# A change to a kernel

A Trainium2 kernel in raw Bass. Each change is traced through the code before it is run; then its result is given, and at the end why.

## The inputs

The reference program's inputs, by name, type and shape:

~~~text
x: float32 [16, 128, 256]
pos_BxS: int32 [16, 128]
cond_2048: float32 [16, 256]
L0_cond_ln1_w: float32 [256]
L0_cond_ln1_tw: float32 [256, 256]
L0_cond_ln2_w: float32 [256]
L0_cond_ln2_tw: float32 [256, 256]
L0_cond_Wq: float32 [256, 256]
L0_cond_Wk: float32 [32, 256]
L0_cond_Wv: float32 [32, 256]
L0_cond_Wo: float32 [256, 256]
L0_cond_Wg: float32 [1024, 256]
L0_cond_Wu: float32 [1024, 256]
L0_cond_Wd: float32 [256, 1024]
~~~

## The kernel

This version passes the check below. Parts that the changes do not touch are left out, as marked.

~~~python
from contextlib import ExitStack
import numpy as np
import concourse.bass as bass
from concourse import mybir
from concourse.alu_op_type import AluOpType as ALU
ACT = mybir.ActivationFunctionType
AX = mybir.AxisListType
F32, F32R, I32 = mybir.dt.float32, mybir.dt.float32r, mybir.dt.int32
F16, BF16 = mybir.dt.float16, mybir.dt.bfloat16
P = 128
B, S, HID = 16, 128, 256
NQ, HD, INTER = 8, 32, 1024
HALF = HD // 2
EPS = 1e-6
ROPE_BASE = 10000.0
C = HID // P
QKV = (NQ + 2) * HD
G = B // 2
TOK = 2 * S
J = INTER // P
NPAIR = J // 2
HH = NQ // 2
VW = 3 * HD + 1
SCALE = float(HD) ** -0.5
LOG_P = 12 * float(np.log(2.0))
TWO_PI = 2 * np.pi
PI_A = 6.28125
PI_B = float(np.round((TWO_PI - PI_A) * 2.0**20) / 2.0**20)
PI_C = float(np.float32(TWO_PI - PI_A - PI_B))
TRIG_STEPS = 12
W_HIGH = ((0, 1, 2), (3, 4), (5, 6), (7,), (8, 9), (10,), (11,))
W_POOL = ((0, 1, 2), (3, 4))
W_DVE = ((), (5, 6), (7,), (8,), (9,), (10, 11))
TAIL = 4
PIECES = (((0, 0, 0, 2, 1, 2, 4), (2, 1, 1, 1, 1, 1, 4)), ((2, 1, 1, 1, 1, 2, 5), (2, 1, 1, 1, 1, 1, 4)))
ROUND = 1.5 * 2.0**23
PI_MAX = float(np.nextafter(np.float32(np.pi), np.float32(0)))
def layer_kernel(nc, x, xT, pos, inv_freq, ident, condT, tw, ln_w, wqkv, wo, wgu, wd, out):
    with ExitStack() as ctx:
        def sb(name, shape, dt=F32):
            return ctx.enter_context(nc.sbuf_tensor(name, shape, dt))
        def bank(name):
            return ctx.enter_context(nc.psum_tensor(name, [P, 512], F32))
        def sem(name):
            return ctx.enter_context(nc.semaphore(name))
        bank_a = bank("bank_a")
        bank_b = bank("bank_b")
        half_ps = [bank("half0_ps"), bank("half1_ps")]
        mlp_ps = ctx.enter_context(nc.psum_tensor("mlp_ps", [P, 4, 2, TOK], F32))
# ... lines 50 to 53 left out
        tw_sb = sb("tw_sb", [P, 2, C, HID])
        lnw_sb = sb("lnw_sb", [P, 2, C])
        wqkv_sb, wqkv_hi, wqkv_lo = sb("wqkv_sb", [P, C, QKV]), sb("wqkv_hi", [P, C, QKV], F32R), sb("wqkv_lo", [P, C, QKV], F32R)
        wo_sb, wo_hi, wo_lo = sb("wo_sb", [P, C, HID]), sb("wo_hi", [P, C, HID], F32R), sb("wo_lo", [P, C, HID], F32R)
        wgu_sb, wgu_hi, wgu_lo = sb("wgu_sb", [P, C, 2, INTER]), sb("wgu_hi", [P, C, 2, INTER], F32R), sb("wgu_lo", [P, C, 2, INTER], F32R)
        wd_sb, wd_hi, wd_lo = sb("wd_sb", [P, J, HID]), sb("wd_hi", [P, J, HID], F32R), sb("wd_lo", [P, J, HID], F32R)
        ada = sb("ada", [P, 2, C, B])
        cos_t, sin_t = sb("cos_t", [P, B, HD]), sb("sin_t", [P, B, HD])
        minus_half, eps, zeros = sb("minus_half", [P, 1]), sb("eps", [P, 1]), sb("zeros", [P, HD])
        x_sb = sb("x_sb", [P, B, HID])
        xT_sb = sb("xT_sb", [P, B, C, S])
        junk1, junk2 = sb("junk1", [P, HID]), sb("junk2", [P, HID])
        ms1, var1, rstd1 = sb("ms1", [P, 2]), sb("var1", [P, 2]), sb("rstd1", [P, 2])
        ms2, var2, rstd2 = sb("ms2", [P, 2]), sb("var2", [P, 2]), sb("rstd2", [P, 2])
        h_hi, h_lo = sb("h_hi", [P, 2, C, S], F32R), sb("h_lo", [P, 2, C, S], F32R)
        qkv = sb("qkv", [P, NQ + 2, HD])
        rope_c, rope_s, roped = sb("rope_c", [P, NQ + 1, HD]), sb("rope_s", [P, NQ + 1, HD]), sb("roped", [P, NQ + 1, HD])
        q_hl = sb("q_hl", [P, NQ, 2, HD], F32R)
        k_hl = sb("k_hl", [P, 2, 4, HD], F32R)
# ... lines 73 to 78 left out
        turns, angle = trig[:, 0], trig[:, 1]
        ang = junk2[:].rearrange("p (b f) -> p b f", f=HALF)
# ... lines 81 to 88 left out
        ld_xT, ld_x, ld_cond, ld_wqkv, ld_rope, ld_ident = (
            sem(n) for n in ("ld_xT", "ld_x", "ld_cond", "ld_wqkv", "ld_rope", "ld_ident"))
        ld_wo, ld_wgu, ld_wd, stored = sem("ld_wo"), sem("ld_wgu"), sem("ld_wd"), sem("stored")
        ada_mm, ada_done, consts_set, zeros_set, ones_set, trig_step, table_done = (
            sem(n) for n in ("ada_mm", "ada_done", "consts_set", "zeros_set", "ones_set", "trig_step", "table_done"))
        qkv_w_hi, qkv_w_lo, o_w_hi, o_w_lo, mlp_w_hi, mlp_w_lo_pool, mlp_w_lo_dve = (
            sem(n) for n in ("qkv_w_hi", "qkv_w_lo", "o_w_hi", "o_w_lo", "mlp_w_hi", "mlp_w_lo_pool", "mlp_w_lo_dve"))
# ... lines 96 to 110 left out
        def wait(engine, semaphore, count):
            if semaphore in primed:
                engine.wait_ge(semaphore, count + 1)
            elif not (isinstance(count, int) and count <= 0):
                engine.wait_ge(semaphore, count)
        def pick(t):
            return bass.ds(t, 1)
        def schedule(engine, part):
            part(0, None, None, True)
            part(1, 0, None, True)
            with engine.Fori(2, G - 1) as g:
                part(g, g - 1, g - 2, True)
            part(G - 1, G - 2, G - 3, False)
            part(None, G - 1, G - 2, False)
# ... lines 125 to 129 left out
            def load_group(g):
                sp.dma_start(xT_sb[:, bass.ds(2 * g, 2)], xT[:, bass.ds(2 * g, 2)]).then_inc(ld_xT, 16)
                sp.dma_start(x_sb[:, bass.ds(2 * g, 2)], x[:, bass.ds(2 * g, 2)]).then_inc(ld_x, 16)
# ... lines 133 to 150 left out
        def _(pool):
# ... lines 152 to 155 left out
            def rstd1_of(t, s):
                wait(pool, sq1_done, t + 1)
                wait(pool, qkv_done, t - 1)
                nc.gpsimd.tensor_tensor(var1[:, s:s + 1], ms1[:, s:s + 1], eps[:], ALU.add).then_inc(var1_done, 1)
                wait(pool, var1_done, t + 1)
                nc.gpsimd.tensor_tensor(rstd1[:, s:s + 1], var1[:, s:s + 1], minus_half[:], ALU.pow).then_inc(rstd1_done, 1)
            def split_v(t):
                v = qkv[:, NQ + 1, :]
                wait(pool, qkv_done, t + 1)
                wait(pool, ctx_mm, 2 * t)
                nc.gpsimd.tensor_tensor(v_parts[:, 0:HD], v, zeros[:], ALU.add).then_inc(v_step, 1)
                wait(pool, v_step, 3 * t + 1)
                nc.gpsimd.tensor_tensor(v_rest[:], v, v_parts[:, 0:HD], ALU.subtract).then_inc(v_step, 1)
                wait(pool, v_step, 3 * t + 2)
                nc.gpsimd.tensor_tensor(v_parts[:, HD:2 * HD], v_rest[:], zeros[:], ALU.add).then_inc(v_step, 1)
                wait(pool, v_step, 3 * t + 3)
                nc.gpsimd.tensor_tensor(v_parts[:, 2 * HD:3 * HD], v_rest[:], v_parts[:, HD:2 * HD],
                                        ALU.subtract).then_inc(v_done, 1)
            def rope_sum(t):
                wait(pool, rope_step, 3 * t + 2)
                wait(pool, q_hi_done, t)
                wait(pool, k_hi_done, t)
                nc.gpsimd.tensor_tensor(roped[:], rope_c[:], rope_s[:], ALU.add).then_inc(rope_step, 1)
            def qk_low(t):
                wait(pool, q_hi_done, t + 1)
                nc.gpsimd.tensor_tensor(q_hl[:, :, 1], roped[:, 0:NQ], q_hl[:, :, 0].bitcast(F32), ALU.subtract).then_inc(q_lo_done, 1)
                wait(pool, k_hi_done, t + 1)
                nc.gpsimd.tensor_tensor(k_hl[:, 1], roped[:, NQ:NQ + 1].broadcast_to([P, 4, HD]), k_hl[:, 0].bitcast(F32),
                                        ALU.subtract).then_inc(k_lo_done, 1)
            def rstd2_of(t, s):
                wait(pool, sq2_done, t + 1)
                wait(pool, x2n_done, t - 1)
                nc.gpsimd.tensor_tensor(var2[:, s:s + 1], ms2[:, s:s + 1], eps[:], ALU.add).then_inc(var2_done, 1)
                wait(pool, var2_done, t + 1)
                nc.gpsimd.tensor_tensor(rstd2[:, s:s + 1], var2[:, s:s + 1], minus_half[:], ALU.pow).then_inc(rstd2_done, 1)
            def low_of_pair(m, q):
                wait(pool, m_hi_done, NPAIR * m + q + 1)
                nc.gpsimd.tensor_tensor(m_lo[:, 2 * q:2 * q + 2], act_m[:, q % 2], m_hi[:, 2 * q:2 * q + 2].bitcast(F32),
                                        ALU.subtract).then_inc(m_lo_done, 1)
            def weight_low(pieces):
                for i in pieces:
                    wide, hi, lo = mlp_w[i]
                    pool.wait_ge(mlp_w_hi, i + 1)
                    nc.gpsimd.tensor_tensor(lo, wide, hi.bitcast(F32), ALU.subtract).then_inc(mlp_w_lo_pool, 1)
            def part(g, m, tail, more):
                if g is None:
                    for q in range(NPAIR):
                        low_of_pair(m, q)
                    return
                for s in range(2):
                    t = 2 * g + s
                    if more or s == 0:
                        qk_low(t + 1)
                    if m is None and s == 0:
                        weight_low(W_POOL[1])
                    if m is not None and s == 1:
                        low_of_pair(m, 1)
                    if more:
                        rstd1_of(t + 2, s)
                    if more or s == 0:
                        split_v(t + 1)
                    if m is not None and s == 1:
                        low_of_pair(m, 2)
                    rstd2_of(t, s)
                    if m is not None and s == 0:
                        low_of_pair(m, 0)
                    if m is not None and s == 1:
                        low_of_pair(m, 3)
                    if more:
                        rope_sum(t + 2)
            pool.wait_ge(consts_set, 3)
            rstd1_of(0, 0)
            rstd1_of(1, 1)
# ... lines 229 to 235 left out
        def _(act):
            act.dma_start(pos_sb[:], pos).then_inc(ld_rope, 16)
            act.dma_start(freq_sb[:], inv_freq).then_inc(ld_rope, 16)
            act.dma_start(lnw_sb[:], ln_w).then_inc(ld_cond, 16)
            act.dma_start(wqkv_sb[:], wqkv).then_inc(ld_wqkv, 16)
            act.dma_start(wo_sb[:], wo).then_inc(ld_wo, 16)
            def square1(t, s, loaded):
                wait(act, ld_x, 16 * loaded)
                wait(act, sq1_done, t)
                wait(act, rstd1_done, t - 1)
                nc.scalar.activation(junk1[:], x_sb[:, pick(t)], ACT.Square, scale=HID ** -0.5,
                                     accum_out=ms1[:, s:s + 1]).then_inc(sq1_done, 1)
            def norm1_high(t, s, loaded):
                wait(act, ld_xT, 16 * loaded)
                wait(act, ada_done, 1)
                wait(act, qkv_mm, t - 1)
                for c in range(C):
                    hi = nc.scalar.activation(h_hi[:, s, c], xT_sb[:, pick(t), c], ACT.Copy, scale=ada[:, 0, c, pick(t)])
                hi.then_inc(h_hi_done, 1)
            def qkv_out(t, s):
                wait(act, qkv_mm, t + 1)
                wait(act, rstd1_done, t + 1)
                wait(act, rope_step, 3 * t)
                wait(act, v_done, t)
                nc.scalar.activation(qkv[:], bank_a[:, 0:QKV].rearrange("p (h d) -> p h d", d=HD), ACT.Copy,
                                     scale=rstd1[:, s:s + 1]).then_inc(qkv_done, 1)
            def qk_high(t):
                wait(act, rope_step, 3 * t + 3)
                wait(act, q_turned, t)
                nc.scalar.activation(q_hl[:, :, 0], roped[:, 0:NQ], ACT.Copy).then_inc(q_hi_done, 1)
                wait(act, k_turned, t)
                nc.scalar.activation(k_hl[:, 0], roped[:, NQ:NQ + 1].broadcast_to([P, 4, HD]), ACT.Copy).then_inc(k_hi_done, 1)
            def k_out(t):
                wait(act, k_turned, t + 1)
                wait(act, scores_mm, 2 * t)
                for i in range(2):
                    rows = slice(64 * i, 64 * i + 64)
                    k = nc.scalar.activation(k_bd[rows, :, i], bank_a[rows, 0:2 * S].rearrange("p (l t) -> p l t", l=2), ACT.Copy)
                k.then_inc(k_ready, 1)
            def q_out(t):
                wait(act, q_turned, t + 1)
                nc.scalar.activation(q_st[:], bank_b[:].rearrange("p (h t) -> p h t", t=S), ACT.Copy).then_inc(q_ready, 1)
            def exps(t, i):
                wait(act, shift_done, 2 * t + i + 1)
                wait(act, p_turned, 2 * (t - 1) + i + 1)
                for h in range(HH * i, HH * i + HH):
                    e = nc.scalar.activation(probs[:, h], half_ps[i][:, (h % HH) * S:(h % HH + 1) * S], ACT.Exp,
                                             scale=SCALE, bias=shift[:, h:h + 1])
                e.then_inc(exp_done, 1)
            def p_high(t, i):
                wait(act, p_turned, 2 * t + i + 1)
                wait(act, ctx_mm, 2 * (t - 1) + i + 1)
                nc.scalar.activation(pT_hi[:, HH * i:HH * i + HH], (bank_b, bank_a)[i][:].rearrange("p (h t) -> p h t", t=S),
                                     ACT.Copy).then_inc(p_hi_done, 1)
            def c_high(t):
                wait(act, c_turned, t + 1)
                wait(act, wo_mm, t)
                nc.scalar.activation(cT_hi[:], bank_a[:, 0:HID].rearrange("p (c t) -> p c t", t=S), ACT.Copy).then_inc(c_hi_done, 1)
            def square2(t, s):
                wait(act, x2_done, t + 1)
                wait(act, sq2_done, t)
                wait(act, rstd2_done, t - 1)
                nc.scalar.activation(junk2[:], x_sb[:, pick(t)], ACT.Square, scale=HID ** -0.5,
                                     accum_out=ms2[:, s:s + 1]).then_inc(sq2_done, 1)
            def norm2_high(t):
                wait(act, x2_turned, t + 1)
                for c in range(C):
                    hi = nc.scalar.activation(h2_hi[:, pick(t), c], mlp_ps[:, 3, 0, c * S:(c + 1) * S].unsqueeze(1), ACT.Copy,
                                              scale=ada[:, 1, c, pick(t)])
                hi.then_inc(h2_hi_done, 1)
            def weight_high(pieces):
                for i in pieces:
                    wide, hi, lo = mlp_w[i]
                    act.wait_ge(*((ld_wgu, 16) if i < len(halves) else (ld_wd, 16)))
                    nc.scalar.activation(hi, wide, ACT.Copy).then_inc(mlp_w_hi, 1)
            def tanh_of_pair(m, q):
                wait(act, gu_mm, NPAIR * m + q + 1)
                wait(act, gate_done, NPAIR * m + q)
                k = 2 * (q % 2)
                nc.scalar.activation(th, mlp_ps[:, k:k + 2, 0], ACT.Tanh, scale=0.5).then_inc(tanh_done, 1)
            def high_of_pair(m, q):
                wait(act, m_done, NPAIR * m + q + 1)
                wait(act, down_mm, 2 * m)
                nc.scalar.activation(m_hi[:, 2 * q:2 * q + 2], act_m[:, q % 2], ACT.Copy).then_inc(m_hi_done, 1)
            def part(g, m, tail, more):
                if g is None:
                    norm2_high(B - 1)
                    for q in range(NPAIR):
                        tanh_of_pair(m, q)
                        high_of_pair(m, q)
                    return
                for s in range(2):
                    t = 2 * g + s
                    mid = more or s == 0
                    p_high(t, 0)
                    p_high(t, 1)
                    if mid:
                        qk_high(t + 1)
                    if not (isinstance(t, int) and t == 0):
                        norm2_high(t - 1)
                    if m is not None and s == 1:
                        high_of_pair(m, 1)
                    if more:
                        square1(t + 2, s, g + 2)
                    if m is None:
                        weight_high(W_HIGH[1 + 3 * s])
                    if mid:
                        k_out(t + 1)
                        q_out(t + 1)
                    if m is not None and s == 1:
                        tanh_of_pair(m, 2)
                    c_high(t)
                    if more:
                        norm1_high(t + 2, s, g + 2)
                    if m is None:
                        weight_high(W_HIGH[2 + 3 * s])
                    if m is not None and s == 1:
                        high_of_pair(m, 2)
                    if mid:
                        exps(t + 1, 0)
                    if m is not None and s == 1:
                        tanh_of_pair(m, 3)
                    square2(t, s)
                    if m is not None and s == 0:
                        tanh_of_pair(m, 0)
                    if more:
                        qkv_out(t + 2, s)
                    if mid:
                        exps(t + 1, 1)
                    if m is None:
                        weight_high(W_HIGH[3 + 3 * s])
                    if m is not None and s == 0:
                        high_of_pair(m, 0)
                        tanh_of_pair(m, 1)
                    if m is not None and s == 1:
                        high_of_pair(m, 3)
            act.wait_ge(ld_wqkv, 16)
            nc.scalar.activation(wqkv_hi[:], wqkv_sb[:], ACT.Copy).then_inc(qkv_w_hi, 1)
            square1(0, 0, 1)
            norm1_high(0, 0, 1)
            square1(1, 1, 1)
            norm1_high(1, 1, 1)
            act.wait_ge(trig_step, TRIG_STEPS)
            for i, sign in ((0, -1.0), (1, 1.0)):
                nc.scalar.activation(sin_t[:, :, i * HALF:(i + 1) * HALF], angle[:, 0], ACT.Sin, scale=sign)
                table = nc.scalar.activation(cos_t[:, :, i * HALF:(i + 1) * HALF], angle[:, 1], ACT.Sin)
            table.then_inc(table_done, 1)
            qkv_out(0, 0)
            act.wait_ge(ld_wo, 16)
            nc.scalar.activation(wo_hi[:], wo_sb[:], ACT.Copy).then_inc(o_w_hi, 1)
            qk_high(0)
            act.wait_ge(zeros_set, 1)
            k_out(0)
            q_out(0)
            weight_high(W_HIGH[0])
            exps(0, 0)
            exps(0, 1)
            qkv_out(1, 1)
            schedule(act, part)
        @block.tensor
        def _(pe):
            def three_passes(out_ap, a_hi, a_lo, b_hi, b_lo, first, last):
                nc.tensor.matmul(out_ap, a_hi, b_hi, start=first, stop=False)
                nc.tensor.matmul(out_ap, a_hi, b_lo, start=False, stop=False)
                return nc.tensor.matmul(out_ap, a_lo, b_hi, start=False, stop=last)
            def project_qkv(t, s):
                wait(pe, h_lo_done, t + 1)
                wait(pe, c_lo_done, t - 1)
                for c in range(C):
                    mm = three_passes(bank_a[:, 0:QKV], h_hi[:, s, c], h_lo[:, s, c], wqkv_hi[:, c], wqkv_lo[:, c],
                                      c == 0, c == C - 1)
                mm.then_inc(qkv_mm, 1)
            def turn_qk(t):
                wait(pe, k_lo_done, t + 1)
                wait(pe, p_lo_done, 2 * t)
                for i in range(2):
                    mm = nc.tensor.transpose(bank_a[:, i * S:(i + 1) * S],
                                             k_hl[:, i].rearrange("p r d -> p (r d)").bitcast(F32), ident_sb[:])
                mm.then_inc(k_turned, 1)
                for i in range(NQ // 2):
                    mm = nc.tensor.transpose(bank_b[:, i * S:(i + 1) * S],
                                             q_hl[:, 2 * i:2 * i + 2].rearrange("p h l d -> p (h l d)").bitcast(F32),
                                             ident_sb[:])
                mm.then_inc(q_turned, 1)
            def scores(t):
                wait(pe, k_ready, t + 1)
                wait(pe, q_ready, t + 1)
                for i in range(2):
                    wait(pe, ctx_done, 2 * (t - 1) + i + 1)
                    for a in range(2):
                        for l in range(2):
                            mm = nc.tensor.matmul(half_ps[i][:, a * 2 * S:(a + 1) * 2 * S], q_st[:, 2 * i + a],
                                                  k_bd[:, l].rearrange("p h t -> p (h t)"), start=(l == 0), stop=(l == 1))
                    mm.then_inc(scores_mm, 1)
            def turn_probs(t, last):
                for i in range(2):
                    wait(pe, exp_done, 2 * t + i + 1)
                    if i == 0:
                        wait(pe, x2_done, t)
                    elif not last:
                        wait(pe, qkv_done, t + 2)
                    for h in range(HH):
                        mm = nc.tensor.transpose((bank_b, bank_a)[i][:, h * S:(h + 1) * S], probs[:, HH * i + h], ident_sb[:])
                    mm.then_inc(p_turned, 1)
            def context(t):
                wait(pe, v_done, t + 1)
                for i in range(2):
                    wait(pe, p_lo_done, 2 * t + i + 1)
                    for h in range(HH):
                        for k, part_of_p in enumerate((pT_hi, pT_lo)):
                            mm = nc.tensor.matmul(half_ps[i][:, h * VW:(h + 1) * VW], part_of_p[:, HH * i + h], v_parts[:],
                                                  start=(k == 0), stop=(k == 1))
                    mm.then_inc(ctx_mm, 1)
            def turn_context(t, mid):
                wait(pe, ctx_done, 2 * t + 2)
                if mid:
                    wait(pe, k_ready, t + 2)
                for c in range(C):
                    mm = nc.tensor.transpose(bank_a[:, c * S:(c + 1) * S],
                                             ctx_n[:, HH * c:HH * c + HH].rearrange("p h d -> p (h d)"), ident_sb[:])
                mm.then_inc(c_turned, 1)
            def project_out(t, mid):
                wait(pe, c_lo_done, t + 1)
                if mid:
                    wait(pe, q_ready, t + 2)
                for c in range(C):
                    mm = three_passes(bank_b[:, 0:HID], cT_hi[:, c], cT_lo[:, c], wo_hi[:, c], wo_lo[:, c], c == 0, c == C - 1)
                mm.then_inc(wo_mm, 1)
            def turn_x2(t, s, pairs):
                wait(pe, x2n_done, t + 1)
                if pairs is not None:
                    wait(pe, m_done, pairs)
                for c in range(C):
                    mm = nc.tensor.transpose(mlp_ps[:, 3, 0, c * S:(c + 1) * S], x2n[:, s, c * P:(c + 1) * P], ident_sb[:])
                mm.then_inc(x2_turned, 1)
            def mlp_piece(m, i, turned):
                if i < 2 * J:
                    j, which = divmod(i, 2)
                    q = j // 2
                    if i == 0:
                        wait(pe, h2_lo_done, 2 * m + 2)
                        wait(pe, y_done, 2 * m - 1)
                    elif i == 2:
                        wait(pe, y_done, 2 * m)
                    elif i % 4 == 0:
                        wait(pe, m_done, NPAIR * m + q - 1)
                    if i == 14 and turned:
                        wait(pe, h2_lo_done, 2 * m + 3)
                    ps = mlp_ps[:, 2 * (q % 2) + j % 2, which].rearrange("p (b t) -> p b t", t=S)
                    for c in range(C):
                        cols = slice(j * P, (j + 1) * P)
                        mm = three_passes(ps, wgu_hi[:, c, which, cols], wgu_lo[:, c, which, cols],
                                          h2_hi[:, bass.ds(2 * m, 2), c], h2_lo[:, bass.ds(2 * m, 2), c], c == 0, c == C - 1)
                    if i % 4 == 3:
                        mm.then_inc(gu_mm, 1)
                else:
                    s, k = ((0, 0), (0, 1), (0, 2), (1, 0), (1, 1), (0, 3), (1, 2), (1, 3))[i - 2 * J]
                    if s == 0 and k == 0:
                        wait(pe, m_done, NPAIR * m + 3)
                    if s == 0:
                        wait(pe, m_lo_done, NPAIR * m + k + 1)
                    for j in (2 * k, 2 * k + 1):
                        tokens = slice(s * S, (s + 1) * S)
                        mm = three_passes(mlp_ps[:, s, 0], m_hi[:, j, tokens], m_lo[:, j, tokens],
                                          wd_hi[:, j], wd_lo[:, j], j == 0, j == J - 1)
                    if k == 3:
                        mm.then_inc(down_mm, 1)
            def part(g, m, tail, more):
                pieces = [(tail, i) for i in range(24 - TAIL, 24) if tail is not None]
                pieces += [(m, i) for i in range(24 if g is None else 24 - TAIL) if m is not None]
                pieces = iter(pieces)
                counts = PIECES[tail is not None]
                def mlp(n):
                    for _ in range(n):
                        which = next(pieces, None)
                        if which is not None:
                            mlp_piece(*which, g is not None)
                if g is None:
                    mlp(2)
                    turn_x2(B - 1, 1, NPAIR * (tail + 1))
                    mlp(26)
                    return
                for s in range(2):
                    n = iter(counts[s])
                    t = 2 * g + s
                    mid = more or s == 0
                    turn_probs(t, not mid)
                    mlp(next(n))
                    if s == 1:
                        turn_x2(t - 1, 0, None if m is None else NPAIR * m + 2)
                    elif not (isinstance(t, int) and t == 0):
                        turn_x2(t - 1, 1, None if tail is None else NPAIR * (tail + 1))
                    context(t)
                    mlp(next(n))
                    if mid:
                        turn_qk(t + 1)
                    mlp(next(n))
                    turn_context(t, mid)
                    mlp(next(n))
                    if mid:
                        scores(t + 1)
                    if m is None and s == 0:
                        pe.wait_ge(o_w_lo, 1)
                    mlp(next(n))
                    project_out(t, mid)
                    mlp(next(n))
                    if more:
                        project_qkv(t + 2, s)
                    mlp(next(n))
                if m is None:
                    pe.wait_ge(mlp_w_lo_pool, sum(map(len, W_POOL)))
                    pe.wait_ge(mlp_w_lo_dve, sum(map(len, W_DVE)))
            pe.wait_ge(ld_cond, 48)
            for n in range(2):
                for c in range(C):
                    for k in range(C):
                        mm = nc.tensor.matmul(half_ps[0][:, (C * n + c) * B:(C * n + c + 1) * B], tw_sb[:, n, k, c * P:(c + 1) * P],
                                              cond_sb[:, k], start=(k == 0), stop=(k == C - 1))
            mm.then_inc(ada_mm, 1)
            pe.wait_ge(qkv_w_lo, 1)
            project_qkv(0, 0)
            pe.wait_ge(ld_ident, 16)
            turn_qk(0)
            scores(0)
            project_qkv(1, 1)
            schedule(pe, part)
        @block.vector
        def _(dve):
            def norm1_low(t, s):
                wait(dve, h_hi_done, t + 1)
                for c in range(C):
                    lo = nc.vector.scalar_tensor_tensor(h_lo[:, s, c], xT_sb[:, pick(t), c].rearrange("p o t -> p (o t)"),
                                                        ada[:, 0, c, pick(t)], h_hi[:, s, c].bitcast(F32), ALU.mult, ALU.subtract)
                lo.then_inc(h_lo_done, 1)
            def rope(t):
                wait(dve, qkv_done, t + 1)
                wait(dve, rope_step, 3 * t)
                nc.vector.tensor_tensor(rope_c[:], qkv[:, 0:NQ + 1], cos_t[:, pick(t)].broadcast_to([P, NQ + 1, HD]),
                                        ALU.mult).then_inc(rope_step, 1)
                for i in range(2):
                    here, there = slice(i * HALF, (i + 1) * HALF), slice((1 - i) * HALF, (2 - i) * HALF)
                    sw = nc.vector.tensor_tensor(rope_s[:, :, here], qkv[:, 0:NQ + 1, there],
                                                 sin_t[:, pick(t), here].broadcast_to([P, NQ + 1, HALF]), ALU.mult)
                sw.then_inc(rope_step, 1)
            def row_max(t, i):
                half = slice(HH * i, HH * i + HH)
                wait(dve, scores_mm, 2 * t + i + 1)
                wait(dve, exp_done, 2 * (t - 1) + i + 1)
                nc.vector.tensor_reduce(smax[:, half], half_ps[i][:].rearrange("p (h t) -> p h t", t=S), AX.X, ALU.max).then_inc(max_done, 1)
                wait(dve, max_done, 2 * t + i + 1)
                nc.vector.tensor_scalar(shift[:, half], smax[:, half], -SCALE, LOG_P, ALU.mult, ALU.add).then_inc(shift_done, 1)
            def p_low(t, i):
                half = slice(HH * i, HH * i + HH)
                wait(dve, p_hi_done, 2 * t + i + 1)
                nc.vector.tensor_tensor(pT_lo[:, half], (bank_b, bank_a)[i][:].rearrange("p (h t) -> p h t", t=S), pT_hi[:, half],
                                        ALU.subtract).then_inc(p_lo_done, 1)
            def context_sums(t, i):
                half = slice(HH * i, HH * i + HH)
                heads_ps = half_ps[i][:, 0:HH * VW].rearrange("p (h w) -> p h w", w=VW)
                wait(dve, ctx_mm, 2 * t + i + 1)
                nc.vector.reciprocal(rden[:, half].unsqueeze(2), heads_ps[:, :, 3 * HD:VW]).then_inc(rden_done, 1)
                nc.vector.tensor_reduce(ctx_sum[:, half], heads_ps[:, :, 0:3 * HD].rearrange("p h (k d) -> p h d k", k=3), AX.X,
                                        ALU.add).then_inc(ctx_summed, 1)
            def normalise(t, i):
                half = slice(HH * i, HH * i + HH)
                wait(dve, rden_done, 2 * t + i + 1)
                wait(dve, ctx_summed, 2 * t + i + 1)
                wait(dve, c_turned, t)
                nc.vector.tensor_tensor(ctx_n[:, half], ctx_sum[:, half], rden[:, half].unsqueeze(2).broadcast_to([P, HH, HD]),
                                        ALU.mult).then_inc(ctx_done, 1)
            def c_low(t):
                wait(dve, c_hi_done, t + 1)
                nc.vector.tensor_tensor(cT_lo[:], bank_a[:, 0:HID].rearrange("p (c t) -> p c t", t=S), cT_hi[:].bitcast(F32),
                                        ALU.subtract).then_inc(c_lo_done, 1)
            def residual(t):
                wait(dve, wo_mm, t + 1)
                nc.vector.tensor_tensor(x_sb[:, pick(t)], x_sb[:, pick(t)], bank_b[:, 0:HID].unsqueeze(1), ALU.add).then_inc(x2_done, 1)
            def norm2(t, s):
                wait(dve, x2_done, t + 1)
                wait(dve, rstd2_done, t + 1)
                wait(dve, x2_turned, t - 1)
                nc.vector.tensor_scalar(x2n[:, s:s + 1], x_sb[:, pick(t)], rstd2[:, s:s + 1], None, ALU.mult).then_inc(x2n_done, 1)
            def norm2_low(t, chunks=range(C)):
                wait(dve, h2_hi_done, t + 1)
                for c in chunks:
                    lo = nc.vector.scalar_tensor_tensor(h2_lo[:, pick(t), c], mlp_ps[:, 3, 0, c * S:(c + 1) * S].unsqueeze(1),
                                                        ada[:, 1, c, pick(t)], h2_hi[:, pick(t), c].bitcast(F32),
                                                        ALU.mult, ALU.subtract)
                if c == C - 1:
                    lo.then_inc(h2_lo_done, 1)
            def weight_low(pieces):
                for i in pieces:
                    wide, hi, lo = mlp_w[i]
                    dve.wait_ge(mlp_w_hi, i + 1)
                    nc.vector.tensor_tensor(lo, wide, hi.bitcast(F32), ALU.subtract).then_inc(mlp_w_lo_dve, 1)
            def gate_pair(m, q):
                silu(m, q)
                gated(m, q)
            def silu(m, q):
                k = 2 * (q % 2)
                wait(dve, tanh_done, NPAIR * m + q + 1)
                wait(dve, m_done, NPAIR * m + q)
                nc.vector.scalar_tensor_tensor(sg, th, 1.0, mlp_ps[:, k:k + 2, 0], ALU.add, ALU.mult).then_inc(gate_done, 1)
            def gated(m, q):
                k = 2 * (q % 2)
                wait(dve, gate_done, NPAIR * m + q + 1)
                wait(dve, m_lo_done, NPAIR * m + q - 1)
                nc.vector.scalar_tensor_tensor(act_m[:, q % 2], sg, 0.5, mlp_ps[:, k:k + 2, 1], ALU.mult, ALU.mult).then_inc(m_done, 1)
            def finish(m, s):
                t = 2 * m + s
                wait(dve, down_mm, t + 1)
                nc.vector.tensor_tensor(x_sb[:, pick(t)], x_sb[:, pick(t)], mlp_ps[:, s, 0].unsqueeze(1), ALU.add).then_inc(y_done, 1)
            def part(g, m, tail, more):
                if g is None:
                    finish(tail, 0)
                    finish(tail, 1)
                    norm2_low(B - 1)
                    for q in range(NPAIR):
                        gate_pair(m, q)
                    finish(m, 0)
                    finish(m, 1)
                    return
                for s in range(2):
                    t = 2 * g + s
                    mid = more or s == 0
                    if m is not None and s == 1:
                        gate_pair(m, 1)
                    p_low(t, 0)
                    p_low(t, 1)
                    later = not (isinstance(t, int) and t == 0)
                    context_sums(t, 0)
                    if tail is not None and s == 0:
                        finish(tail, 0)
                    normalise(t, 0)
                    context_sums(t, 1)
                    if later:
                        norm2_low(t - 1, [0])
                    normalise(t, 1)
                    if later:
                        norm2_low(t - 1, [1])
                    if tail is not None and s == 0:
                        finish(tail, 1)
                    if m is None:
                        weight_low(W_DVE[3 * s])
                    if m is not None and s == 1:
                        silu(m, 2)
                    c_low(t)
                    if m is not None and s == 1:
                        gated(m, 2)
                    if more:
                        norm1_low(t + 2, s)
                    if m is None:
                        weight_low(W_DVE[1 + 3 * s])
                    if mid:
                        row_max(t + 1, 0)
                        row_max(t + 1, 1)
                    residual(t)
                    if m is not None:
                        gate_pair(m, 3 * s)
                    if more:
                        rope(t + 2)
                    norm2(t, s)
                    if m is None:
                        weight_low(W_DVE[2 + 3 * s])
            nc.vector.memset(minus_half[:], -0.5).then_inc(consts_set, 1)
            nc.vector.memset(eps[:], EPS).then_inc(consts_set, 1)
            nc.vector.memset(zeros[:], 0.0).then_inc(consts_set, 1)
            steps = [0]
            def step(ins):
                steps[0] += 1
                ins.then_inc(trig_step, 1)
                dve.wait_ge(trig_step, steps[0])
            dve.wait_ge(ld_rope, 32)
            step(nc.vector.tensor_copy(pos_f[:], pos_sb[:]))
            step(nc.vector.tensor_tensor(ang, pos_f[:].unsqueeze(2).broadcast_to([P, B, HALF]),
                                         freq_sb[:].unsqueeze(1).broadcast_to([P, B, HALF]), ALU.mult))
            step(nc.vector.tensor_scalar(turns[:, 0], ang, 1 / TWO_PI, None, ALU.mult))
            step(nc.vector.tensor_scalar(turns[:, 1], ang, 1 / TWO_PI, 0.25, ALU.mult, ALU.add))
            step(nc.vector.tensor_scalar(turns, turns, ROUND, ROUND, ALU.add, ALU.subtract))
            step(nc.vector.tensor_copy(angle[:, 0], ang))
            step(nc.vector.tensor_copy(angle[:, 1], ang))
            for piece in (PI_A, PI_B, PI_C):
                step(nc.vector.scalar_tensor_tensor(angle, turns, -piece, angle, ALU.mult, ALU.add))
            step(nc.vector.tensor_scalar(angle[:, 1], angle[:, 1], np.pi / 2, None, ALU.add))
            step(nc.vector.tensor_scalar(angle, angle, PI_MAX, -PI_MAX, ALU.min, ALU.max))
            assert steps[0] == TRIG_STEPS
            dve.wait_ge(ld_wqkv, 16)
            dve.wait_ge(qkv_w_hi, 1)
            nc.vector.tensor_tensor(wqkv_lo[:], wqkv_sb[:], wqkv_hi[:].bitcast(F32), ALU.subtract).then_inc(qkv_w_lo, 1)
            dve.wait_ge(ada_mm, 1)
            dve.wait_ge(ld_cond, 48)
            for n in range(2):
                for c in range(C):
                    a = nc.vector.tensor_scalar(ada[:, n, c], half_ps[0][:, (C * n + c) * B:(C * n + c + 1) * B], 1.0,
                                                lnw_sb[:, n, c:c + 1], ALU.add, ALU.mult)
            a.then_inc(ada_done, 1)
            dve.wait_ge(ada_done, 1)
            norm1_low(0, 0)
            norm1_low(1, 1)
            dve.wait_ge(table_done, 1)
            rope(0)
            row_max(0, 0)
            row_max(0, 1)
            dve.wait_ge(ld_wo, 16)
            dve.wait_ge(o_w_hi, 1)
            nc.vector.tensor_tensor(wo_lo[:], wo_sb[:], wo_hi[:].bitcast(F32), ALU.subtract).then_inc(o_w_lo, 1)
            rope(1)
            schedule(dve, part)
def kernel(x, pos_BxS, cond_2048, L0_cond_ln1_w, L0_cond_ln1_tw, L0_cond_ln2_w, L0_cond_ln2_tw, L0_cond_Wq, L0_cond_Wk,
# ... lines 745 to 747 left out
    def rows(a):
        a = np.asarray(a)
        return np.ascontiguousarray(np.moveaxis(a.reshape(-1, P, *a.shape[1:]), 0, 1))
    x = np.asarray(x)
    freq = (1.0 / ROPE_BASE ** (np.arange(0, HD, 2, dtype=np.float32) / HD)).astype(np.float32)
    arrays = {
# ... lines 754 to 756 left out
        "inv_freq": np.tile(freq, (P, 1)),
# ... lines 758 to 767 left out
    args = [nc.dram_tensor(f"in_{n}_dram", a.shape, mybir.dt.from_np(a.dtype), kind="ExternalInput").ap() for n, a in arrays.items()]
    out = nc.dram_tensor("out_dram", (S, B, HID), F32, kind="ExternalOutput").ap()
# ... lines 770 to 773 left out
~~~

## The check

Each version is built for the chip and then run in the instruction-level simulator with its race detector on. The run must end, and the outputs must be finite and agree with the reference within bounds. A version can fail by a data race, a semaphore race, a deadlock, NaN or inf, wrong values, a read of memory that it has not written, or a refusal by the build. The simulator fills memory that was never written with NaN and refuses most reads of bytes that still belong to an earlier tile. The race detector takes semaphore waits and drains, with what follows from them, as order. Queue order serves between TensorE's matmuls and transposes, except in the row-tile case below; on another engine it does not order a compute instruction's write after an earlier compute instruction's read, whatever the distance. It also counts as data races, when nothing orders them, two engines on one PSUM bank and 32-partition quadrant, reads included; two matmuls from different row tiles of one tiling mode into one bank and quadrant; and two Pool instructions in which different Q7 cores both read or both write the same 16 partitions, the cores being counted from each operand's start partition. A wait on an engine's compute instruction covers its earlier compute instructions. Most reads of SBUF or PSUM bytes last written under another tensor's name are refused, padding included.

## Change 1, to the kernel above

~~~diff
--- before.py
+++ after.py
@@ -27,12 +27,13 @@
 PI_A = 6.28125
 PI_B = float(np.round((TWO_PI - PI_A) * 2.0**20) / 2.0**20)
 PI_C = float(np.float32(TWO_PI - PI_A - PI_B))
-TRIG_STEPS = 12
-W_HIGH = ((0, 1, 2), (3, 4), (5, 6), (7,), (8, 9), (10,), (11,))
-W_POOL = ((0, 1, 2), (3, 4))
-W_DVE = ((), (5, 6), (7,), (8,), (9,), (10, 11))
+TRIG_STEPS = 10
+W_HIGH = ((0, 1, 2), (3, 4), (5, 6), (7,), (8, 9), (10, 11), ())
+W_POOL = ((0, 1, 2), (3, 4), (10, 11))
+W_DVE = ((5,), (6,), (7,), (8,), (9,), ())
 TAIL = 4
-PIECES = (((0, 0, 0, 2, 1, 2, 4), (2, 1, 1, 1, 1, 1, 4)), ((2, 1, 1, 1, 1, 2, 5), (2, 1, 1, 1, 1, 1, 4)))
+PIECES = (((0, 0, 0, 0, 2, 1, 2, 4), (0, 2, 1, 1, 1, 1, 1, 4)), ((1, 1, 1, 1, 1, 1, 2, 5), (0, 2, 1, 1, 1, 1, 1, 4)),
+          ((1, 1, 1, 1, 1, 1, 2, 5), (0, 2, 3, 0, 2, 0, 5, 0)))
 ROUND = 1.5 * 2.0**23
 PI_MAX = float(np.nextafter(np.float32(np.pi), np.float32(0)))
 def layer_kernel(nc, x, xT, pos, inv_freq, ident, condT, tw, ln_w, wqkv, wo, wgu, wd, out):
@@ -60,6 +61,7 @@
         ada = sb("ada", [P, 2, C, B])
         cos_t, sin_t = sb("cos_t", [P, B, HD]), sb("sin_t", [P, B, HD])
         minus_half, eps, zeros = sb("minus_half", [P, 1]), sb("eps", [P, 1]), sb("zeros", [P, HD])
+        table_load = sb("table_load", [P, 2])
         x_sb = sb("x_sb", [P, B, HID])
         xT_sb = sb("xT_sb", [P, B, C, S])
         junk1, junk2 = sb("junk1", [P, HID]), sb("junk2", [P, HID])
@@ -214,6 +216,8 @@
                         rstd1_of(t + 2, s)
                     if more or s == 0:
                         split_v(t + 1)
+                    if m is None and s == 1:
+                        weight_low(W_POOL[2])
                     if m is not None and s == 1:
                         low_of_pair(m, 2)
                     rstd2_of(t, s)
@@ -329,9 +333,11 @@
                     mid = more or s == 0
                     p_high(t, 0)
                     p_high(t, 1)
+                    if s == 0 and not (isinstance(t, int) and t == 0):
+                        norm2_high(t - 1)
                     if mid:
                         qk_high(t + 1)
-                    if not (isinstance(t, int) and t == 0):
+                    if s == 1:
                         norm2_high(t - 1)
                     if m is not None and s == 1:
                         high_of_pair(m, 1)
@@ -353,9 +359,11 @@
                         high_of_pair(m, 2)
                     if mid:
                         exps(t + 1, 0)
-                    if m is not None and s == 1:
+                    if m is not None and s == 1 and more:
                         tanh_of_pair(m, 3)
                     square2(t, s)
+                    if not more and s == 1:
+                        tanh_of_pair(m, 3)
                     if m is not None and s == 0:
                         tanh_of_pair(m, 0)
                     if more:
@@ -369,21 +377,24 @@
                         tanh_of_pair(m, 1)
                     if m is not None and s == 1:
                         high_of_pair(m, 3)
+            act.wait_ge(consts_set, 3)
+            nc.scalar.activation(table_load[:, 0:1], eps[:], ACT.Sin)
+            square1(0, 0, 1)
             act.wait_ge(ld_wqkv, 16)
             nc.scalar.activation(wqkv_hi[:], wqkv_sb[:], ACT.Copy).then_inc(qkv_w_hi, 1)
-            square1(0, 0, 1)
             norm1_high(0, 0, 1)
-            square1(1, 1, 1)
-            norm1_high(1, 1, 1)
             act.wait_ge(trig_step, TRIG_STEPS)
             for i, sign in ((0, -1.0), (1, 1.0)):
                 nc.scalar.activation(sin_t[:, :, i * HALF:(i + 1) * HALF], angle[:, 0], ACT.Sin, scale=sign)
                 table = nc.scalar.activation(cos_t[:, :, i * HALF:(i + 1) * HALF], angle[:, 1], ACT.Sin)
             table.then_inc(table_done, 1)
             qkv_out(0, 0)
+            square1(1, 1, 1)
+            norm1_high(1, 1, 1)
             act.wait_ge(ld_wo, 16)
             nc.scalar.activation(wo_hi[:], wo_sb[:], ACT.Copy).then_inc(o_w_hi, 1)
             qk_high(0)
+            nc.scalar.activation(table_load[:, 1:2], eps[:], ACT.Exp)
             act.wait_ge(zeros_set, 1)
             k_out(0)
             q_out(0)
@@ -489,7 +500,7 @@
                     if i % 4 == 3:
                         mm.then_inc(gu_mm, 1)
                 else:
-                    s, k = ((0, 0), (0, 1), (0, 2), (1, 0), (1, 1), (0, 3), (1, 2), (1, 3))[i - 2 * J]
+                    s, k = ((0, 0), (0, 1), (0, 2), (1, 0), (1, 1), (1, 2), (0, 3), (1, 3))[i - 2 * J]
                     if s == 0 and k == 0:
                         wait(pe, m_done, NPAIR * m + 3)
                     if s == 0:
@@ -501,19 +512,17 @@
                     if k == 3:
                         mm.then_inc(down_mm, 1)
             def part(g, m, tail, more):
-                pieces = [(tail, i) for i in range(24 - TAIL, 24) if tail is not None]
-                pieces += [(m, i) for i in range(24 if g is None else 24 - TAIL) if m is not None]
+                pieces = [(tail, i) for i in range(24 - TAIL, 24) if tail is not None and g is not None]
+                pieces += [(m, i) for i in range(24 - TAIL if more else 24) if m is not None]
                 pieces = iter(pieces)
-                counts = PIECES[tail is not None]
+                counts = PIECES[0 if tail is None else 1 if more else 2]
                 def mlp(n):
                     for _ in range(n):
                         which = next(pieces, None)
                         if which is not None:
                             mlp_piece(*which, g is not None)
                 if g is None:
-                    mlp(2)
-                    turn_x2(B - 1, 1, NPAIR * (tail + 1))
-                    mlp(26)
+                    mlp(24)
                     return
                 for s in range(2):
                     n = iter(counts[s])
@@ -521,10 +530,11 @@
                     mid = more or s == 0
                     turn_probs(t, not mid)
                     mlp(next(n))
+                    if s == 0 and not (isinstance(t, int) and t == 0):
+                        turn_x2(t - 1, 1, None if tail is None else NPAIR * (tail + 1))
+                    mlp(next(n))
                     if s == 1:
                         turn_x2(t - 1, 0, None if m is None else NPAIR * m + 2)
-                    elif not (isinstance(t, int) and t == 0):
-                        turn_x2(t - 1, 1, None if tail is None else NPAIR * (tail + 1))
                     context(t)
                     mlp(next(n))
                     if mid:
@@ -542,6 +552,9 @@
                     if more:
                         project_qkv(t + 2, s)
                     mlp(next(n))
+                if not more:
+                    turn_x2(B - 1, 1, NPAIR * (m + 1))
+                    mlp(3)
                 if m is None:
                     pe.wait_ge(mlp_w_lo_pool, sum(map(len, W_POOL)))
                     pe.wait_ge(mlp_w_lo_dve, sum(map(len, W_DVE)))
@@ -549,9 +562,9 @@
             for n in range(2):
                 for c in range(C):
                     for k in range(C):
-                        mm = nc.tensor.matmul(half_ps[0][:, (C * n + c) * B:(C * n + c + 1) * B], tw_sb[:, n, k, c * P:(c + 1) * P],
+                        mm = nc.tensor.matmul(half_ps[n][:, c * B:(c + 1) * B], tw_sb[:, n, k, c * P:(c + 1) * P],
                                               cond_sb[:, k], start=(k == 0), stop=(k == C - 1))
-            mm.then_inc(ada_mm, 1)
+                mm.then_inc(ada_mm, 1)
             pe.wait_ge(qkv_w_lo, 1)
             project_qkv(0, 0)
             pe.wait_ge(ld_ident, 16)
@@ -647,9 +660,9 @@
                 nc.vector.tensor_tensor(x_sb[:, pick(t)], x_sb[:, pick(t)], mlp_ps[:, s, 0].unsqueeze(1), ALU.add).then_inc(y_done, 1)
             def part(g, m, tail, more):
                 if g is None:
+                    norm2_low(B - 1)
                     finish(tail, 0)
                     finish(tail, 1)
-                    norm2_low(B - 1)
                     for q in range(NPAIR):
                         gate_pair(m, q)
                     finish(m, 0)
@@ -662,18 +675,18 @@
                         gate_pair(m, 1)
                     p_low(t, 0)
                     p_low(t, 1)
-                    later = not (isinstance(t, int) and t == 0)
+                    if s == 0 and not (isinstance(t, int) and t == 0):
+                        norm2_low(t - 1)
                     context_sums(t, 0)
+                    normalise(t, 0)
+                    context_sums(t, 1)
+                    if s == 1:
+                        norm2_low(t - 1, [0])
+                    normalise(t, 1)
+                    if s == 1:
+                        norm2_low(t - 1, [1])
                     if tail is not None and s == 0:
                         finish(tail, 0)
-                    normalise(t, 0)
-                    context_sums(t, 1)
-                    if later:
-                        norm2_low(t - 1, [0])
-                    normalise(t, 1)
-                    if later:
-                        norm2_low(t - 1, [1])
-                    if tail is not None and s == 0:
                         finish(tail, 1)
                     if m is None:
                         weight_low(W_DVE[3 * s])
@@ -690,11 +703,15 @@
                         row_max(t + 1, 0)
                         row_max(t + 1, 1)
                     residual(t)
-                    if m is not None:
+                    if m is not None and (more or s == 0):
                         gate_pair(m, 3 * s)
+                    if not more and s == 1:
+                        silu(m, 3)
                     if more:
                         rope(t + 2)
                     norm2(t, s)
+                    if not more and s == 1:
+                        gated(m, 3)
                     if m is None:
                         weight_low(W_DVE[2 + 3 * s])
             nc.vector.memset(minus_half[:], -0.5).then_inc(consts_set, 1)
@@ -705,6 +722,12 @@
                 steps[0] += 1
                 ins.then_inc(trig_step, 1)
                 dve.wait_ge(trig_step, steps[0])
+            def ada_of(n):
+                dve.wait_ge(ada_mm, n + 1)
+                for c in range(C):
+                    a = nc.vector.tensor_scalar(ada[:, n, c], half_ps[n][:, c * B:(c + 1) * B], 1.0,
+                                                lnw_sb[:, n, c:c + 1], ALU.add, ALU.mult)
+                a.then_inc(ada_done, 1)
             dve.wait_ge(ld_rope, 32)
             step(nc.vector.tensor_copy(pos_f[:], pos_sb[:]))
             step(nc.vector.tensor_tensor(ang, pos_f[:].unsqueeze(2).broadcast_to([P, B, HALF]),
@@ -712,25 +735,20 @@
             step(nc.vector.tensor_scalar(turns[:, 0], ang, 1 / TWO_PI, None, ALU.mult))
             step(nc.vector.tensor_scalar(turns[:, 1], ang, 1 / TWO_PI, 0.25, ALU.mult, ALU.add))
             step(nc.vector.tensor_scalar(turns, turns, ROUND, ROUND, ALU.add, ALU.subtract))
-            step(nc.vector.tensor_copy(angle[:, 0], ang))
-            step(nc.vector.tensor_copy(angle[:, 1], ang))
-            for piece in (PI_A, PI_B, PI_C):
-                step(nc.vector.scalar_tensor_tensor(angle, turns, -piece, angle, ALU.mult, ALU.add))
+            step(nc.vector.scalar_tensor_tensor(angle, turns, -PI_A, ang.unsqueeze(1).broadcast_to([P, 2, B, HALF]), ALU.mult, ALU.add))
+            dve.wait_ge(ld_cond, 48)
+            ada_of(0)
+            dve.wait_ge(ld_wqkv, 16)
+            dve.wait_ge(qkv_w_hi, 1)
+            nc.vector.tensor_tensor(wqkv_lo[:], wqkv_sb[:], wqkv_hi[:].bitcast(F32), ALU.subtract).then_inc(qkv_w_lo, 1)
+            step(nc.vector.scalar_tensor_tensor(angle, turns, -PI_B, angle, ALU.mult, ALU.add))
+            dve.wait_ge(ada_done, 1)
+            norm1_low(0, 0)
+            step(nc.vector.scalar_tensor_tensor(angle, turns, -PI_C, angle, ALU.mult, ALU.add))
             step(nc.vector.tensor_scalar(angle[:, 1], angle[:, 1], np.pi / 2, None, ALU.add))
             step(nc.vector.tensor_scalar(angle, angle, PI_MAX, -PI_MAX, ALU.min, ALU.max))
             assert steps[0] == TRIG_STEPS
-            dve.wait_ge(ld_wqkv, 16)
-            dve.wait_ge(qkv_w_hi, 1)
-            nc.vector.tensor_tensor(wqkv_lo[:], wqkv_sb[:], wqkv_hi[:].bitcast(F32), ALU.subtract).then_inc(qkv_w_lo, 1)
-            dve.wait_ge(ada_mm, 1)
-            dve.wait_ge(ld_cond, 48)
-            for n in range(2):
-                for c in range(C):
-                    a = nc.vector.tensor_scalar(ada[:, n, c], half_ps[0][:, (C * n + c) * B:(C * n + c + 1) * B], 1.0,
-                                                lnw_sb[:, n, c:c + 1], ALU.add, ALU.mult)
-            a.then_inc(ada_done, 1)
-            dve.wait_ge(ada_done, 1)
-            norm1_low(0, 0)
+            ada_of(1)
             norm1_low(1, 1)
             dve.wait_ge(table_done, 1)
             rope(0)
~~~

### Trace

1. The diff, hunk by hunk.
- Constants: `TRIG_STEPS` 12 to 10; pieces 10 and 11 are now both in `W_HIGH[5]` and in `W_POOL[2]`; piece 5 moves to `W_DVE[0]`; `PIECES` has eight counts per `s` and a third table.
- New SBUF tensor `table_load` [P, 2].
- Pool: `weight_low(W_POOL[2])` after `split_v` in group 0, `s == 1`.
- ACT part: `norm2_high(t - 1)` precedes `qk_high` for `s == 0`; the last group's `tanh_of_pair(m, 3)` follows `square2`.
- ACT prologue: two writes to `table_load`; `square1(1, 1, 1)` and `norm1_high(1, 1, 1)` follow `qkv_out(0, 0)`.
- PE: down order swaps (0,3) and (1,2); the last group runs all 24 pieces and `turn_x2(B - 1, ...)`; the ada matmuls go to `half_ps[n]`, one `ada_mm` increment per `n`.
- DVE part: `norm2_low`, `finish`, `silu(m, 3)`, `gated(m, 3)` move.
- DVE prologue: `ada_of(n)`, two increments of `ada_done`; trig steps interleaved.

2. Trig chain. Five steps up to the rounding, then `PI_A`, `PI_B`, `PI_C`, the quarter turn and the clamp: 10, equal to `TRIG_STEPS`. The `PI_A` step writes both halves of `angle` from `turns` and `ang`, so the removed copies are replaced. The broadcast of `ang` has three free dims with a step of 0 that cannot merge. The Trainium skill does not say how many dims a `scalar_tensor_tensor` input may have, so a refusal by the build stays open. `ang` aliases `junk2`; `square2` writes it after ACT's `wait_ge(trig_step, TRIG_STEPS)`.

3. `table_load`. It reads `eps` behind `act.wait_ge(consts_set, 3)`. The two writes hit columns 0 and 1, and nothing reads them. EPS lies inside the Sin range.

4. `ada_done` has two increments now. `norm1_high` waits for 1 and reads `ada[:, 0]`, the first increment. `norm2_high(0)` reads `ada[:, 1]` with no wait on 2. Chain: it waits `x2_turned >= 1`, PE waited `x2n_done >= 1`, which DVE's `norm2(0, 0)` raises, later on DVE than `ada_of(1)`; a wait on a compute instruction covers the engine's earlier compute instructions. DVE's own read in `norm2_low(0)` waits `h2_hi_done`, which follows from the same chain. Covered.

5. PSUM banks of the ada results. PE writes `half_ps[1]` while DVE reads `half_ps[0]`: different banks. Can `scores(0)` overwrite `half_ps[1]` before `ada_of(1)` has read it? Its wait `ctx_done >= 2*(t-1)+i+1` is at most 0 and is skipped unless primed. But it waits `k_ready >= 1`, from `k_out(0)`, from `k_turned`, `k_lo_done`, `k_hi_done`, and `qk_high(0)` waits `rope_step >= 3`, which rests on DVE's `rope(0)`, issued after `ada_of(1)`. The overwrite is ordered.

6. Prologue progress. DVE `norm1_low(0, 0)` needs `h_hi_done >= 1`; ACT reaches `norm1_high(0, 0, 1)` before its trig wait and there needs only `ada_done >= 1` from DVE. ACT `qkv_out(0, 0)` needs `rstd1_done >= 1` (Pool after `square1(0)`) and `qkv_mm >= 1` (`h_lo_done >= 1`, `qkv_w_lo`). DVE then blocks in `norm1_low(1, 1)` until ACT passes `qkv_out(0, 0)`, which needs nothing later from DVE. No cycle. The rest of Pool's prologue and the `primed` set are left out.

7. Weight pieces. Sums: Pool 3+2+2 = 7, DVE 5, all twelve pieces, and PE's waits are computed from the tables. DVE's piece 5 follows `normalise(0, 1)` and needs `mlp_w_hi >= 6`, written by `W_HIGH[2]` after `c_high(0)` and `norm1_high(2, ...)`. `c_high(0)` needs `c_turned >= 1`: `ctx_done >= 2` is already raised and `k_out(1)` is earlier on ACT. `norm1_high(2)` needs `qkv_mm >= 1`. It resolves. Piece 6 precedes `row_max(1, ·)` and is ready by then; piece 7 follows `exps(1, 1)`; 8 follows `square1(3)`; 9 likewise. Pool's pieces 10 and 11 need `W_HIGH[5]`, after `c_high(1)`; that needs `context(1)` and `k_out(2)`, hence `qk_low(2)`, earlier on Pool. `rstd2_of(1, 1)` comes after and blocks nothing before it.

8. Piece counts. Table 0: 9+11 = 20. Table 1: 13+11 = 24 = 4 tail + 20. Table 2: 13+12+3 = 28 = 4+24. In `s == 0` of table 1, tail pieces 20 to 23 fall after `turn_probs`, after `turn_x2`, after `context`, after `turn_qk`. Pieces 0 and onward start after `turn_context`, and `scores` follows piece 0's slot.

9. Steady group, deadlock question. `turn_x2(t - 1, 1)` now precedes piece 21; it needs `x2n_done >= t` and `m_done >= 4*(tail+1)`, both from the previous group. ACT `norm2_high(t - 1)` follows `p_high(t, 1)`; DVE `norm2_low(t - 1)` follows `p_low(t, 1)`; `context(t)` needs only `v_done` and `p_lo_done`. DVE `finish(tail, 0)` needs `down_mm >= 2*tail+1`, now from piece 22, and `finish(tail, 1)` needs piece 23. Piece 23 follows `turn_qk(t + 1)`, which needs `k_lo_done`, from `qk_high(t + 1)`, behind `norm2_high(t - 1)`, available. `turn_context` needs `normalise(t, 1)`, before the finishes. Piece 0 waits `y_done >= 2m - 1` after `turn_context`; `finish(tail, 0)` waits on nothing later. `scores` follows, `row_max` is after the finishes.

10. Down order and data. Piece 21 is now (1,2), reading `m_hi`, `m_lo` pair 2; piece 18, (0,2), waited `m_lo_done >= 4m+3`. Piece 22, (0,3), waits `4m+4`, covering piece 23. `down_mm` still counts `s = 0` first. The groups sit in banks `mlp_ps[:, 0]` and `[:, 1]`, each started at `j == 0`. Piece 19 writes slot 1 after piece 16's `m_done >= 4m+3`.

11. Bank `mlp_ps[:, 3]`. `turn_x2(t - 1, 1)` writes after `gated(tail, 3)`. Piece 6 writes it after piece 0's `h2_lo_done >= 2m+2`, which covers `norm2_low(2m+1)`. DVE's reads wait on ACT's `h2_hi_done`. In `s == 1`, `turn_x2(t - 1, 0)` waits `m_done >= 4m+2`.

12. Last group, g = 7, m = 6, s = 1, t = 15. Pieces 9, 10 precede `turn_x2(14, 0)`; 11 to 13 follow `context`, piece 12 needing `m_done >= 26` from the first `gate_pair`. Pieces 14, 15 follow `turn_context`; 14 waits `h2_lo_done >= 15`, from `norm2_low(14, [1])`. After `project_out`, pieces 16 to 20: 16 needs `m_done >= 27`, `gated(6, 2)` after `c_low(15)`; 18 needs `m_lo_done >= 27`, Pool `low_of_pair(6, 2)` before `rstd2_of`. ACT: `high_of_pair(6, 2)`, `square2(15)`, `tanh_of_pair(6, 3)`. DVE: `residual(15)`, `silu(6, 3)` (needs `tanh_done >= 28`, after `square2`, which needs only `residual` from DVE), `norm2(15)`, `gated(6, 3)`. `turn_x2(15, 1, 28)` then passes; pieces 21 to 23 follow, 22 needing Pool's `low_of_pair(6, 3)`, reachable.

13. Final part, m = 7. DVE `norm2_low(15)` waits ACT's `norm2_high(15)`, after `high_of_pair(6, 3)`; then `finish(6, ·)` gives `y_done` 13 and 14, as pieces 0 and 2 require. Piece 6 is covered by `h2_lo_done >= 16`; piece 14 follows piece 12's `m_done >= 30`.

14. Weighing. No cycle, unordered access or miscount was found. The riskiest new access is `scores(0)` over `half_ps[1]`, closed by `wait(act, rope_step, 3 * t + 3)` through `k_ready`. The open risk is a build refusal of the broadcast `scalar_tensor_tensor`. A pass is the forecast.

Verdict before the run: it passes the check (chance of passing: 62 in 100).

### Result

The version passed the check.

## Why change 1 passed

A near version failed with a data race:

~~~text
PsumBankConflict: PSUM bank conflict (core 0): DVE READ(half0_ps) and the earlier PE WRITE(half0_ps) both use PSUM bank 2, partitions 0-31, and nothing orders them: the earlier instruction is PE instruction #8 and engine DVE is only synchronized with PE instructions through #4.
Prior Instruction I-1162 :  PE Matmult out=[dt.float32@half0_ps_set+48:[[512, 128], [1, 16]]] in=[dt.float32@cond_sb_set+16:[[32, 128], [1, 16]], dt.float32@tw_sb_set+896:[[1024, 128], [1, 128]]] start_tensor_calc=False stop_tensor_calc=True tile_size=(128, 128) tile_position=(0, 0)  update:S[ada_mm]++1
[cut]
~~~

From that version to this one:

~~~diff
--- before.py
+++ after.py
@@ -563,5 +563,5 @@
                 for c in range(C):
                     for k in range(C):
-                        mm = nc.tensor.matmul(half_ps[0][:, (C * n + c) * B:(C * n + c + 1) * B], tw_sb[:, n, k, c * P:(c + 1) * P],
+                        mm = nc.tensor.matmul(half_ps[n][:, c * B:(c + 1) * B], tw_sb[:, n, k, c * P:(c + 1) * P],
                                               cond_sb[:, k], start=(k == 0), stop=(k == C - 1))
                 mm.then_inc(ada_mm, 1)
@@ -726,5 +726,5 @@
                 dve.wait_ge(ada_mm, n + 1)
                 for c in range(C):
-                    a = nc.vector.tensor_scalar(ada[:, n, c], half_ps[0][:, (C * n + c) * B:(C * n + c + 1) * B], 1.0,
+                    a = nc.vector.tensor_scalar(ada[:, n, c], half_ps[n][:, c * B:(c + 1) * B], 1.0,
                                                 lnw_sb[:, n, c:c + 1], ALU.add, ALU.mult)
                 a.then_inc(ada_done, 1)
~~~

The change splits the one `ada_mm` increment into two, so DVE's `ada_of(0)` starts after `dve.wait_ge(ada_mm, n + 1)` with a count of 1, while PE may still be running the four `n = 1` matmuls. The Trainium skill's page "PSUM — Partial Sum Buffer" states that two engines on one bank and quadrant collide even at different columns, and the check counts the same.

The line that keeps it right is the output `half_ps[n][:, c * B:(c + 1) * B]`, with the matching read in `ada_of`. `half0_ps` and `half1_ps` are separate [P, 512] fp32 tensors, one bank each.

The near version keeps all four groups in `half_ps[0]`. Its message names a PE write at `half0_ps_set+48`, which is (2·1 + 1)·16, the last `n = 1` group, PE instruction #8 of 2·2·2. DVE is synchronized only through #4, the last `n = 0` matmul. The read is likely `ada_of(0)`, columns 0 to 31: disjoint from 48 to 63, yet in bank 2. Message and skill page agree.

The original kernel also used `half_ps[0]` for all groups; its single increment sat on the eighth matmul, so the read followed every write. A run on the chip: not run.

The trace in hindsight. Step 5 decided it: "PE writes `half_ps[1]` while DVE reads `half_ps[0]`: different banks", with the `rope(0)` chain that orders `scores(0)` after `ada_of(1)`. The result settles step 2's doubt: the build accepts the broadcast of `ang` in `scalar_tensor_tensor`. It also settles, for the simulator, what rested on left-out lines: steps 5, 6 and 7 lean on Pool's prologue (`rope_sum(0)`, `qk_low(0)`, `W_POOL[0]`) and the `primed` set, and steps 7 and 10 on the layout of `mlp_w` and the buffers that are not printed.

To carry over. When one semaphore increment after a run of matmuls is split so that a reader starts early, check that the matmuls still to come write a different PSUM bank (or quadrant) from the one being read; different columns of one bank are not enough.
